# A change to a kernel

A Trainium2 kernel in Tile for eight cores. Each change is traced through the code before it is run; then its result is given, and at the end why.

## The reference

~~~python
import numpy as np
import jax
import jax.numpy as jnp
def _softmax(x, axis=-1):
    return jax.nn.softmax(x, axis=axis)
def _gelu(x):
    return jax.nn.gelu(x, approximate=True)
def _silu(x):
    return jax.nn.silu(x)
def _sigmoid(x):
    return jax.nn.sigmoid(x)
def _layernorm(x, axis=-1, eps=1e-05):
    m = jnp.mean(x, axis=axis, keepdims=True)
    v = jnp.var(x, axis=axis, keepdims=True)
    return (x - m) / jnp.sqrt(v + eps)
def _scatter_add(tgt, idx, src, axis=0):
    return tgt.at[idx].add(src)
def _segment_sum(src, seg, n):
    return jax.ops.segment_sum(src, seg, n)
kernel_name = 'mk_adj_ffn_d1_adj_r2_e3c1ee'
def setup_float32(seed: int=0):
    np.random.seed(seed)
    _w = jnp.asarray
    def _rec_inputs():
        import jax
        import jax.numpy as jnp
        _gk = jax.random.key(0)
        x = -0.0002928 + 1 * jax.random.normal(jax.random.fold_in(_gk, 1), (16, 512, 128), jnp.float32)
        _w = (1.0 + jnp.arange(512, dtype=jnp.float32)) ** (-0.5)
        _w = _w / _w.mean()
        _pij = jnp.clip(0.00390625 * _w[:, None] * _w[None, :], 0.0, 1.0)
        _a = jax.random.uniform(jax.random.fold_in(_gk, 2), (16, 512, 512)) < _pij
        _af = _a.astype(jnp.float32)
        _af = _af * jax.random.uniform(jax.random.fold_in(_gk, 3), (16, 512, 512), jnp.float32, 0.05, 0.999995)
        adj = _af
        return (x, adj)
    x, adj = _rec_inputs()
    def _L0_gnn_setup():
        import jax, jax.numpy as jnp
        import numpy as np
        B, N, D = (4, 2048, 128)
        DENSITY = 0.02
        key = jax.random.key(0)
        kx, ka1, ka2, kwt, kbt, kwh, kth = jax.random.split(key, 7)
        x = jax.random.normal(kx, (B, N, D), dtype=jnp.float32)
        mask = jax.random.uniform(ka1, (B, N, N)) < DENSITY
        vals = jax.random.uniform(ka2, (B, N, N), dtype=jnp.float32)
        adj = jnp.where(mask, vals, 0.0).astype(jnp.float32)
        s = 0.02
        W_t = s * jax.random.normal(kwt, (D, D), dtype=jnp.float32)
        b_t = s * jax.random.normal(kbt, (D,), dtype=jnp.float32)
        W_h = s * jax.random.normal(kwh, (D, D), dtype=jnp.float32)
        theta = s * jax.random.normal(kth, (D, D), dtype=jnp.float32)
        return {'x': x, 'adj': adj, 'W_t': W_t, 'b_t': b_t, 'W_h': W_h, 'theta': theta}
    _L0_gnn_all = _L0_gnn_setup()
    _L0_gnn_in = {k: v for k, v in _L0_gnn_all.items() if k in ('W_t', 'b_t', 'W_h', 'theta')}
    del _L0_gnn_all
    def _L0_ffn_setup():
        import jax, jax.numpy as jnp
        import numpy as np
        B, S, D, F, E, K = (8, 1024, 128, 512, 8, 2)
        key = jax.random.key(0)
        ks = jax.random.split(key, 10)
        s = 0.02
        return {'x': jax.random.normal(ks[0], (B, S, D), dtype=jnp.float32), 'Wr': jax.random.normal(ks[1], (D, E), dtype=jnp.float32) * s, 'W1s': jax.random.normal(ks[2], (D, F), dtype=jnp.float32) * s, 'b1s': jnp.zeros((F,), dtype=jnp.float32), 'W2s': jax.random.normal(ks[3], (F, D), dtype=jnp.float32) * s, 'b2s': jnp.zeros((D,), dtype=jnp.float32), 'W1p': jax.random.normal(ks[4], (E, D, F), dtype=jnp.float32) * s, 'b1p': jnp.zeros((E, F), dtype=jnp.float32), 'W2p': jax.random.normal(ks[5], (E, F, D), dtype=jnp.float32) * s, 'b2p': jnp.zeros((E, D), dtype=jnp.float32)}
    _L0_ffn_all = _L0_ffn_setup()
    _L0_ffn_in = {k: v for k, v in _L0_ffn_all.items() if k in ('Wr', 'W1s', 'b1s', 'W2s', 'b2s', 'W1p', 'b1p', 'W2p', 'b2p')}
    del _L0_ffn_all
    return {'x': x, 'adj': adj, 'L0_gnn_W_t': _L0_gnn_in['W_t'], 'L0_gnn_b_t': _L0_gnn_in['b_t'], 'L0_gnn_W_h': _L0_gnn_in['W_h'], 'L0_gnn_theta': _L0_gnn_in['theta'], 'L0_ffn_Wr': _L0_ffn_in['Wr'], 'L0_ffn_W1s': _L0_ffn_in['W1s'], 'L0_ffn_b1s': _L0_ffn_in['b1s'], 'L0_ffn_W2s': _L0_ffn_in['W2s'], 'L0_ffn_b2s': _L0_ffn_in['b2s'], 'L0_ffn_W1p': _L0_ffn_in['W1p'], 'L0_ffn_b1p': _L0_ffn_in['b1p'], 'L0_ffn_W2p': _L0_ffn_in['W2p'], 'L0_ffn_b2p': _L0_ffn_in['b2p']}
def reference_float32(x, adj, L0_gnn_W_t, L0_gnn_b_t, L0_gnn_W_h, L0_gnn_theta, L0_ffn_Wr, L0_ffn_W1s, L0_ffn_b1s, L0_ffn_W2s, L0_ffn_b2s, L0_ffn_W1p, L0_ffn_b1p, L0_ffn_W2p, L0_ffn_b2p):
    import jax
    import jax.numpy as jnp
    def _L0_gnn_ref(x, adj, W_t, b_t, W_h, theta):
        import jax, jax.numpy as jnp
        import numpy as np
        B, N, D = (4, 2048, 128)
        DENSITY = 0.02
        in_degrees = jnp.sum(adj, axis=-1)
        norm = jnp.power(in_degrees + 1e-06, -0.5)[..., None]
        f_hom = jnp.einsum('bnd,de->bne', x, theta) * norm
        f_hom = jnp.einsum('bnm,bmd->bnd', adj, f_hom) * norm
        f_het = jnp.einsum('bnd,de->bne', x, W_h)
        gate = jax.nn.sigmoid(jnp.einsum('bnd,de->bne', x, W_t) + b_t)
        out = gate * f_hom + (1.0 - gate) * f_het
        return jax.nn.elu(out)
    def _L0_ffn_ref(x, Wr, W1s, b1s, W2s, b2s, W1p, b1p, W2p, b2p):
        import jax, jax.numpy as jnp
        import numpy as np
        B, S, D, F, E, K = (8, 1024, 128, 512, 8, 2)
        gelu = lambda t: jax.nn.gelu(t, approximate=False)
        shared = gelu(x @ W1s + b1s) @ W2s + b2s
        rw = jax.nn.softmax(x @ Wr, axis=-1)
        topw, topi = jax.lax.top_k(rw, K)
        topw = topw / jnp.sum(topw, axis=-1, keepdims=True)
        mask = jnp.sum(jax.nn.one_hot(topi, E, dtype=topw.dtype) * topw[..., None], axis=-2)
        h = gelu(jnp.einsum('bsd,edf->bsef', x, W1p) + b1p)
        priv = jnp.einsum('bsef,efd->bsed', h, W2p) + b2p
        routed = jnp.einsum('bsed,bse->bsd', priv, mask)
        return shared + routed
    x = x + _L0_gnn_ref(_layernorm(x, axis=-1), adj, L0_gnn_W_t, L0_gnn_b_t, L0_gnn_W_h, L0_gnn_theta)
    x = x + _L0_ffn_ref(_layernorm(x, axis=-1), L0_ffn_Wr, L0_ffn_W1s, L0_ffn_b1s, L0_ffn_W2s, L0_ffn_b2s, L0_ffn_W1p, L0_ffn_b1p, L0_ffn_W2p, L0_ffn_b2p)
    return x
_drawn_inputs = setup_float32
def setup_float32(seed=0):
    import zlib
    import numpy as np
    out = dict(_drawn_inputs(seed))
    spreads = {'L0_ffn_b1s': (0.0, 0.8),
     'L0_ffn_b2s': (0.0, 0.8),
     'L0_ffn_b1p': (0.0, 0.8),
     'L0_ffn_b2p': (0.0, 2.0)}
    factors = {'L0_gnn_b_t': 5.716,
     'L0_gnn_W_h': 8.0,
     'L0_ffn_Wr': 8.0,
     'L0_ffn_W1s': 8.0,
     'L0_ffn_W2s': 8.0,
     'L0_ffn_W1p': 8.0,
     'L0_ffn_W2p': 8.0}
    for name, (base, spread) in spreads.items():
        noise = np.random.default_rng([zlib.crc32(name.encode()), seed]).standard_normal(out[name].shape)
        drawn = base * np.exp(spread * noise) if base else spread * noise
        out[name] = jnp.asarray(drawn.astype(out[name].dtype))
    for name, factor in factors.items():
        out[name] = (out[name] * factor).astype(out[name].dtype)
    return out
def setup_inputs():
    return {k: jnp.asarray(v).astype(jnp.bfloat16) for k, v in setup_float32(0).items()}
def reference(**inputs):
    out = reference_float32(**{k: v.astype(jnp.float32) for k, v in inputs.items()})
    return jax.tree.map(lambda v: v.astype(jnp.bfloat16), out)
~~~

## The kernel

This version passes the check below.

~~~python
from contextlib import ExitStack
import concourse.bass as bass
import concourse.tile as tile
from concourse import mybir
from concourse.masks import make_identity, make_upper_triangular
F32 = mybir.dt.float32
BF = mybir.dt.bfloat16
ACTF = mybir.ActivationFunctionType
OP = mybir.AluOpType
PE = mybir.EngineType.PE
C = 104
def input_shard_spec():
    ax = ("core_a", "core_b", "hbm")
    return {"x": (ax, None, None), "adj": (ax, None, None)}
def kernel(tc, ins, outs):
    nc = tc.nc
    out = outs[0]
    with ExitStack() as es:
        cst = es.enter_context(tc.tile_pool(name="cst", bufs=1))
        wrk = es.enter_context(tc.tile_pool(name="wrk", bufs=2))
        hp = es.enter_context(tc.tile_pool(name="hp", bufs=2))
        ps1 = es.enter_context(tc.psum_pool(name="ps1", bufs=4))
        ps2 = es.enter_context(tc.psum_pool(name="ps2", bufs=2))
        ones = cst.tile([128, 512], BF, name="ones")
        nc.vector.memset(ones[:], 1.0)
        ident = cst.tile([128, 128], BF, name="ident")
        make_identity(nc, ident[:])
        neghalf = cst.tile([128, 4], F32, name="neghalf")
        nc.vector.memset(neghalf[:], -0.5)
        eps = cst.tile([128, 2], F32, name="eps")
        nc.vector.memset(eps[:, 0:1], 1e-5)
        nc.vector.memset(eps[:, 1:2], 1e-6)
        upper = cst.tile([128, 128], BF, name="upper")
        make_upper_triangular(nc, upper[:], 1.0, diag=False)
        iota_i = cst.tile([128, C, 4], mybir.dt.int32, name="iota_i")
        nc.gpsimd.iota(iota_i[:], pattern=[[1, C], [0, 4]], base=0, channel_multiplier=0)
        iota = cst.tile([128, C, 4], BF, name="iota")
        nc.vector.tensor_copy(iota[:], iota_i[:])
        x_sb = cst.tile([128, 8, 128], BF, name="x_sb")
        adj_sb = cst.tile([128, 8, 512], BF, name="adj_sb")
        wg = cst.tile([128, 3, 128], BF, name="wg")
        bt = cst.tile([1, 128], BF, name="bt")
        wr = cst.tile([128, 8], BF, name="wr")
        wrl = cst.tile([128, 8], BF, name="wrl")
        wr2 = cst.tile([128, 16], BF, name="wr2")
        nc.gpsimd.memset(wr2[:], 0.0)
        b2 = cst.tile([128, 128], BF, name="b2")
        nc.gpsimd.memset(b2[:], 0.0)
        w1 = cst.tile([128, 9, 512], BF, name="w1")
        w1l = cst.tile([128, 9, 512], BF, name="w1l")
        w2 = cst.tile([128, 9, 4, 128], BF, name="w2")
        def load_x(b, eng):
            eng.dma_start(out=x_sb[:, b * 4:b * 4 + 4, :], in_=ins["x"][b].rearrange("(p i) d -> p i d", i=4))
        def load_adj(b, eng):
            eng.dma_start(out=adj_sb[:, b * 4:b * 4 + 4, :], in_=ins["adj"][b].rearrange("(p i) m -> p i m", i=4))
        load_x(0, nc.sync)
        load_x(1, nc.sync)
        load_adj(0, nc.sync)
        nc.scalar.dma_start(out=wg[:, 2, :], in_=ins["L0_gnn_theta"][:, :])
        load_adj(1, nc.sync)
        nc.scalar.dma_start(out=wg[:, 0, :], in_=ins["L0_gnn_W_t"][:, :])
        nc.scalar.dma_start(out=wg[:, 1, :], in_=ins["L0_gnn_W_h"][:, :])
        nc.scalar.dma_start(out=bt[:], in_=ins["L0_gnn_b_t"][:].rearrange("(o d) -> o d", o=1))
        nc.sync.dma_start(out=wr[:], in_=ins["L0_ffn_Wr"][:, :])
        nc.sync.dma_start(out=wrl[0:127, :], in_=ins["L0_ffn_Wr"][127:128, :].to_broadcast([127, 8]))
        nc.sync.dma_start(out=w1[0:127, 8, :], in_=ins["L0_ffn_W1s"][0:127, :])
        nc.sync.dma_start(out=w1l[0:127, 8, :], in_=ins["L0_ffn_W1s"][127:128, :].to_broadcast([127, 512]))
        nc.sync.dma_start(out=w1[127:128, 8, :], in_=ins["L0_ffn_b1s"][:].rearrange("(o f) -> o f", o=1))
        nc.sync.dma_start(out=w1[127:128, 0:8, :], in_=ins["L0_ffn_b1p"][:, :].rearrange("e (o f) -> o e f", o=1))
        for lo, hi in ((0, 2), (2, 8)):
            nc.sync.dma_start(out=w1[0:127, lo:hi, :], in_=ins["L0_ffn_W1p"][lo:hi, 0:127, :].rearrange("e d f -> d e f"))
            nc.sync.dma_start(out=w1l[0:127, lo:hi, :], in_=ins["L0_ffn_W1p"][lo:hi, 127:128, :].rearrange("e d f -> d e f").to_broadcast([127, hi - lo, 512]))
        nc.sync.dma_start(out=b2[8:16, :], in_=ins["L0_ffn_b2p"][:, :])
        nc.sync.dma_start(out=b2[16:17, :], in_=ins["L0_ffn_b2s"][:].rearrange("(o d) -> o d", o=1))
        nc.sync.dma_start(out=w2[:, 8, :, :], in_=ins["L0_ffn_W2s"][:, :].rearrange("(t p) d -> p t d", p=128))
        for lo, hi in ((0, 2), (2, 5), (5, 8)):
            nc.sync.dma_start(out=w2[:, lo:hi, :, :].rearrange("p e t d -> p (e t) d"), in_=ins["L0_ffn_W2p"][lo:hi].rearrange("e (t p) d -> p (e t) d", p=128))
        adjT = cst.tile([128, 2, 4, 512], BF, name="adjT")
        xn = cst.tile([128, 8, 128], BF, name="xn")
        xnT = cst.tile([128, 8, 128], BF, name="xnT")
        xn2 = cst.tile([128, 8, 128], BF, name="xn2")
        xn2T = cst.tile([128, 8, 128], BF, name="xn2T")
        x1 = cst.tile([128, 8, 128], F32, name="x1")
        nc.vector.memset(xn2[:, :, 127:128], 1.0)
        pmw = cst.tile([128, 8, 20], BF, name="pmw")
        nc.vector.memset(pmw[:], 1.0)
        maskT = cst.tile([128, 8, 128], BF, name="maskT")
        nc.gpsimd.memset(maskT[:], 0.0)
        iota_pi = cst.tile([128, 1], mybir.dt.int32, name="iota_pi")
        nc.gpsimd.iota(iota_pi[:], pattern=[[0, 1]], base=0, channel_multiplier=1)
        iota_p = cst.tile([128, 1], F32, name="iota_p")
        nc.vector.tensor_copy(iota_p[:], iota_pi[:])
        span_i = cst.tile([1, 2, 8, 8], mybir.dt.int32, name="span_i")
        nc.gpsimd.iota(span_i[:, 0], pattern=[[0, 8], [1, 8]], base=1, channel_multiplier=0)
        nc.gpsimd.iota(span_i[:, 1], pattern=[[0, 8], [-1, 8]], base=8, channel_multiplier=0)
        span = cst.tile([1, 2, 64], F32, name="span")
        nc.gpsimd.tensor_copy(span[:], span_i[:].rearrange("o k t e -> o k (t e)"))
        pmd = nc.dram_tensor("pmd", [4, 16, 256], BF)
        warm = ps2.tile([128, 512], F32, name="warm", tag="q")
        for _ in range(9):
            nc.tensor.matmul(warm[:], lhsT=ones[:, 0:128], rhs=ones[:], start=True, stop=True)
        rsd = cst.tile([128, 8], F32, name="rsd")
        nrm = cst.tile([128, 8], F32, name="nrm")
        hnrm = cst.tile([128, 8], F32, name="hnrm")
        st = cst.tile([128, 8, 6], F32, name="st")
        mv = cst.tile([128, 8, 2], F32, name="mv")
        vd = cst.tile([128, 8, 2], F32, name="vd")
        deg = cst.tile([128, 8], F32, name="deg")
        xm1 = cst.tile([128, 8, 128], F32, name="xm1")
        z = cst.tile([128, 8, 128], BF, name="z")
        tg = cst.tile([128, 8, 128], F32, name="tg")
        a2 = cst.tile([128, 8, 128], F32, name="a2")
        gh = cst.tile([128, 8, 128], F32, name="gh")
        oo = cst.tile([128, 8, 128], F32, name="oo")
        nm2 = cst.tile([128, 8], F32, name="nm2")
        junk = cst.tile([128, 1], F32, name="junk")
        rl = cst.tile([128, 8, 128], F32, name="rl")
        tp = cst.tile([128, 4, 128], F32, name="tp")
        ee = cst.tile([128, 8, 128], F32, name="ee")
        ppx = cst.tile([128, 8, 128], F32, name="ppx")
        st2 = cst.tile([128, 8, 6], F32, name="st2")
        mv2 = cst.tile([128, 8, 2], F32, name="mv2")
        ve2 = cst.tile([128, 8], F32, name="ve2")
        rs2 = cst.tile([128, 8], F32, name="rs2")
        V, S, G, T = nc.vector, nc.scalar, nc.gpsimd, nc.tensor
        hold = {}
        def stats(b):
            for t in range(b * 4, b * 4 + 4):
                V.bn_stats(out=st[:, t, :], in_=x_sb[:, t, :])
            for t in range(b * 4, b * 4 + 4):
                V.bn_aggr(out=mv[:, t, :], in_=st[:, t, :])
        def degrees(b):
            pd = ps1.tile([128, 4], F32, name="pd", tag="p")
            for i in range(4):
                for mt in range(4):
                    T.matmul(pd[:, i:i + 1], lhsT=adjT[:, b, mt, i * 128:(i + 1) * 128], rhs=ones[:, 0:1], start=(mt == 0), stop=(mt == 3))
            hold["pd", b] = pd
        def apply_v(t):
            V.tensor_scalar(out=xn[:, t, :], in0=x_sb[:, t, :], scalar1=mv[:, t, 0:1], scalar2=rsd[:, t:t + 1], op0=OP.subtract, op1=OP.mult)
        def apply_g(t):
            G.tensor_scalar(out=xn[:, t, :], in0=x_sb[:, t, :], scalar1=mv[:, t, 0:1], scalar2=rsd[:, t:t + 1], op0=OP.subtract, op1=OP.mult)
        def less1(b):
            for t in range(b * 4, b * 4 + 4):
                G.tensor_scalar(out=xm1[:, t, :], in0=x_sb[:, t, :], scalar1=1.0, scalar2=-1.0, op0=OP.mult, op1=OP.add)
        def adj_t(b, mt):
            pa = ps1.tile([128, 4, 128], BF, name="pa", tag="p")
            for i in range(4):
                T.transpose(pa[:, i, :], adj_sb[:, b * 4 + i, mt::4], ident[:])
            hold["pa", b, mt] = pa
        def adj_t1(mts):
            if "pa1" not in hold:
                pa1 = ps2.tile([128, 4, 4, 128], BF, name="pa1", tag="q")
                hold["pa1"] = pa1
            for mt in mts:
                for i in range(4):
                    T.transpose(hold["pa1"][:, mt, i, :], adj_sb[:, 4 + i, mt::4], ident[:])
        def adj_c1(lo, hi):
            S.copy(adjT[:, 1, lo:hi, :], hold["pa1"][:, lo:hi].rearrange("p m i n -> p m (i n)"))
        def adj_c(b, mt, eng):
            src = hold["pa", b, mt][:].rearrange("p i n -> p (i n)")
            if eng is S:
                S.copy(adjT[:, b, mt, :], src)
            else:
                V.tensor_copy(adjT[:, b, mt, :], src)
        def trans(src, dst, t0, nt, eng):
            pt = ps1.tile([128, nt, 128], BF, name="pt", tag="p")
            for i in range(nt):
                T.transpose(pt[:, i, :], src[:, t0 + i, :], ident[:])
            if eng is S:
                S.copy(dst[:, t0:t0 + nt, :], pt[:])
            else:
                V.tensor_copy(dst[:, t0:t0 + nt, :], pt[:])
        def hom(b):
            pz = ps1.tile([128, 4, 128], F32, name="pz", tag="p")
            for i in range(4):
                T.matmul(pz[:, i, :], lhsT=xnT[:, b * 4 + i, :], rhs=wg[:, 2, :], start=True, stop=True)
            hold["pz", b] = pz
        def zscale(b, eng):
            t0 = b * 4
            if eng is V:
                V.tensor_tensor(out=z[:, t0:t0 + 4, :], in0=hold["pz", b][:], in1=nrm[:, t0:t0 + 4].unsqueeze(2).to_broadcast([128, 4, 128]), op=OP.mult)
            else:
                for i in range(4):
                    S.mul(z[:, t0 + i, :], hold["pz", b][:, i, :], nrm[:, t0 + i:t0 + i + 1])
        def gates(b):
            pth = ps2.tile([128, 4, 256], F32, name="pth", tag="q")
            for i in range(4):
                T.matmul(pth[:, i, :], lhsT=xnT[:, b * 4 + i, :], rhs=wg[:, 0:2, :].rearrange("p k d -> p (k d)"), start=True, stop=False)
                T.matmul(pth[:, i, 0:128], lhsT=ones[0:1, 0:128], rhs=bt[:], start=False, stop=True)
            hold["pth", b] = pth
        def tanh_g(b):
            S.activation(tg[:, b * 4:b * 4 + 4, :], hold["pth", b][:, :, 0:128], ACTF.Tanh, scale=0.5)
        def het(b):
            V.scalar_tensor_tensor(out=a2[:, b * 4:b * 4 + 4, :], in0=tg[:, b * 4:b * 4 + 4, :], scalar=1.0, in1=hold["pth", b][:, :, 128:256], op0=OP.subtract, op1=OP.mult)
        def het_g(b):
            s = slice(b * 4, b * 4 + 4)
            S.copy(hs[:], hold["pth", b][:, :, 128:256])
            G.tensor_tensor(out=a2[:, s, :], in0=tg[:, s, :], in1=hs[:], op=OP.mult)
            G.tensor_tensor(out=a2[:, s, :], in0=a2[:, s, :], in1=hs[:], op=OP.subtract)
        def heat(n):
            if "heat" not in hold:
                hold["heat"] = ps2.tile([128, 512], F32, name="heat", tag="q")
            for _ in range(n):
                T.matmul(hold["heat"][:], lhsT=ones[:, 0:128], rhs=ones[:], start=True, stop=True)
        def agg(b, h):
            ph = ps1.tile([128, 2, 128], F32, name="ph", tag="p")
            for i in range(2):
                n0 = (h * 2 + i) * 128
                for mt in range(4):
                    T.matmul(ph[:, i, :], lhsT=adjT[:, b, mt, n0:n0 + 128], rhs=z[:, b * 4 + mt, :], start=(mt == 0), stop=(mt == 3))
            hold["ph", b, h] = ph
        def half(b, h):
            return slice(b * 4 + h * 2, b * 4 + h * 2 + 2)
        def gain(t):
            G.tensor_scalar(out=tp[:, t - 4, :], in0=tg[:, t, :], scalar1=1.0, scalar2=hnrm[:, t:t + 1], op0=OP.add, op1=OP.mult)
        def mix(b, h):
            s = half(b, h)
            if b:
                V.tensor_tensor(out=gh[:, s, :], in0=tp[:, h * 2:h * 2 + 2, :], in1=hold["ph", b, h][:], op=OP.mult)
                return
            V.scalar_tensor_tensor(out=gh[:, s, :], in0=tg[:, s, :], scalar=1.0, in1=hold["ph", b, h][:], op0=OP.add, op1=OP.mult)
        def osum(b, h):
            s = half(b, h)
            if b:
                G.tensor_tensor(out=oo[:, s, :], in0=gh[:, s, :], in1=a2[:, s, :], op=OP.add)
                return
            for t in range(s.start, s.stop):
                V.scalar_tensor_tensor(out=oo[:, t, :], in0=gh[:, t, :], scalar=hnrm[:, t:t + 1], in1=a2[:, t, :], op0=OP.mult, op1=OP.add)
        def neg(b, h):
            s = half(b, h)
            if b == 0:
                V.tensor_scalar(out=gh[:, s, :], in0=oo[:, s, :], scalar1=0.0, scalar2=-1.0, op0=OP.min, op1=OP.mult)
            else:
                S.activation(gh[:, s, :], oo[:, s, :], ACTF.Relu, scale=-1.0)
        def expo(b, h):
            s = half(b, h)
            S.activation(ee[:, s, :], gh[:, s, :], ACTF.Exp, scale=-1.0)
        def relux(b, h):
            s = half(b, h)
            S.activation(rl[:, s, :], oo[:, s, :], ACTF.Relu)
            G.tensor_tensor(out=ppx[:, s, :], in0=rl[:, s, :], in1=xm1[:, s, :], op=OP.add)
        def resid(b, h):
            s = half(b, h)
            V.tensor_tensor(out=x1[:, s, :], in0=ee[:, s, :], in1=ppx[:, s, :], op=OP.add)
        def stats2(b, h):
            s = half(b, h)
            for t in range(s.start, s.stop):
                V.bn_stats(out=st2[:, t, :], in_=x1[:, t, :])
            for t in range(s.start, s.stop):
                V.bn_aggr(out=mv2[:, t, :], in_=st2[:, t, :])
            V.tensor_scalar(out=ve2[:, s], in0=mv2[:, s, 1], scalar1=1e-5, scalar2=None, op0=OP.add)
            G.tensor_tensor(out=rs2[:, s], in0=ve2[:, s], in1=neghalf[:, 0:2], op=OP.pow)
        def apply2(b, h):
            t = half(b, h).start
            V.scalar_tensor_tensor(out=nm2[:, t:t + 1], in0=mv2[:, t, 0:1], scalar=-1.0, in1=rs2[:, t:t + 1], op0=OP.mult, op1=OP.mult)
            V.tensor_scalar(out=xn2[:, t + 1, 0:127], in0=x1[:, t + 1, 0:127], scalar1=mv2[:, t + 1, 0:1], scalar2=rs2[:, t + 1:t + 2], op0=OP.subtract, op1=OP.mult)
            S.activation(xn2[:, t, 0:127], x1[:, t, 0:127], ACTF.Identity, bias=nm2[:, t:t + 1], scale=rs2[:, t:t + 1])
        def trans2(b, h):
            trans(xn2, xn2T, b * 4 + h * 2, 2, V)
        def wsub(e):
            V.tensor_tensor(out=w1[0:127, e, :], in0=w1[0:127, e, :], in1=w1l[0:127, e, :], op=OP.subtract)
        wrf = cst.tile([128, 8], F32, name="wrf")
        def wsub_g(e):
            G.tensor_tensor(out=w1[0:127, e, :], in0=w1[0:127, e, :], in1=w1l[0:127, e, :], op=OP.subtract)
        def wrsub():
            G.tensor_tensor(out=wrf[0:127, :], in0=wr[0:127, :], in1=wrl[0:127, :], op=OP.subtract)
            G.tensor_copy(wr2[0:127, 0:8], wrf[0:127, :])
            G.tensor_tensor(out=wr2[0:127, 8:16], in0=wrf[0:127, :], in1=wr2[0:127, 0:8], op=OP.subtract)
        lgs = cst.tile([128, 8, 8], F32, name="lgs")
        selb = cst.tile([128, 8, 8], BF, name="selb")
        ovf = cst.tile([128, 8, 8], BF, name="ovf")
        st_ = [cst.tile([128, 16 * C + 96], BF, name=f"slot{k}") for k in range(2)]
        hhs = [cst.tile([128, 8 * C + 24], BF, name=f"hh{k}") for k in range(4)]
        for k in range(2):
            nc.gpsimd.memset(st_[k][:, 16 * C:], 0.0)
        for k in range(4):
            nc.gpsimd.memset(hhs[k][:, 8 * C:], 0.0)
        xgs = [cst.tile([128, 8, C], BF, name=f"xg{k}") for k in range(2)]
        pts = [cst.tile([128, 8, 256], BF, name=f"pts{k}") for k in range(2)]
        pmb = [cst.tile([128, 16, 256], BF, name=f"pmb{k}") for k in range(3)]
        ys = [cst.tile([128, 8, 128], BF, name=f"ys{k}") for k in range(2)]
        for k in range(2):
            nc.gpsimd.memset(ys[k][:], 0.0)
        def route_a(g, ng=1):
            t0, nt = g * 2, ng * 2
            pl = ps1.tile([128, nt, 16], F32, name="pl", tag="p")
            for i in range(nt):
                T.matmul(pl[:, i, :], lhsT=xn2T[:, t0 + i, :], rhs=wr2[:], start=True, stop=True)
            lo = wrk.tile([128, nt, 8], F32, name=f"lo{ng}")
            V.tensor_copy(lo[:], pl[:, :, 8:16])
            V.tensor_tensor(out=lgs[:, t0:t0 + nt, :], in0=pl[:, :, 0:8], in1=lo[:], op=OP.add)
        def route_b(g, ng=1):
            t0, nt = g * 2, ng * 2
            lg = lgs[:, t0:t0 + nt, :]
            top = wrk.tile([128, nt, 8], F32, name=f"top{ng}")
            for i in range(nt):
                V.max(out=top[:, i, :], in_=lgs[:, t0 + i, :])
            V.tensor_tensor(out=selb[:, t0:t0 + nt, :], in0=lg, in1=top[:, :, 1:2].to_broadcast([128, nt, 8]), op=OP.is_ge)
            sm = wrk.tile([128, nt, 1], F32, name=f"sm{ng}")
            V.tensor_tensor(out=sm[:], in0=top[:, :, 0:1], in1=top[:, :, 1:2], op=OP.add)
            dl = wrk.tile([128, nt, 8], F32, name=f"dl{ng}")
            V.scalar_tensor_tensor(out=dl[:], in0=sm[:].to_broadcast([128, nt, 8]), scalar=-0.5, in1=lg, op0=OP.mult, op1=OP.add)
            hold["dl", g] = dl
        def route_t(g, ng=1):
            td = wrk.tile([128, ng * 2, 8], F32, name=f"td{ng}")
            S.activation(td[:], hold["dl", g][:], ACTF.Tanh)
            hold["td", g] = td
        def route_p(g, ng=1):
            t0, nt = g * 2, ng * 2
            s = slice(t0, t0 + nt)
            pq = ps1.tile([128, nt, 8], F32, name="pq", tag="p")
            for i in range(0, nt, 2):
                T.matmul(pq[:, i, :], lhsT=upper[:], rhs=selb[:, t0 + i, :], start=True, stop=True)
                T.matmul(pq[:, i + 1, :], lhsT=upper[:], rhs=selb[:, t0 + i + 1, :], start=True, stop=False)
                T.matmul(pq[:, i + 1, :], lhsT=ones[:, 0:128], rhs=selb[:, t0 + i, :], start=False, stop=True)
            off = wrk.tile([128, nt, 8], F32, name=f"off{ng}")
            V.tensor_scalar(out=off[:], in0=selb[:, s, :], scalar1=-1000.0, scalar2=1000.0, op0=OP.mult, op1=OP.add)
            V.tensor_tensor(out=pmw[:, s, 0:8], in0=pq[:], in1=off[:], op=OP.add)
        def over(g, ng=1):
            s = slice(g * 2, (g + ng) * 2)
            V.scalar_tensor_tensor(out=ovf[:, s, :], in0=pmw[:, s, 0:8], scalar=float(C), in1=selb[:, s, :], op0=OP.is_ge, op1=OP.mult)
        def count():
            pf = ps1.tile([1, 64], F32, name="pf", tag="p")
            T.matmul(pf[:], lhsT=ones[:, 0:1], rhs=ovf[:].rearrange("p t e -> p (t e)"), start=True, stop=True)
            hold["pf"] = pf
        def extent():
            pf = hold["pf"]
            novs = cst.tile([1, 2, 64], F32, name="novs")
            V.scalar_tensor_tensor(out=novs[:], in0=pf[:].unsqueeze(1).to_broadcast([1, 2, 64]), scalar=1.0, in1=span[:], op0=OP.min, op1=OP.mult)
            nov = cst.tile([1, 2], F32, name="nov")
            V.tensor_reduce(out=nov[:], in_=novs[:], axis=mybir.AxisListType.X, op=OP.max)
            novi = cst.tile([1, 2], mybir.dt.int32, name="novi")
            V.tensor_copy(novi[:], nov[:])
            hold["novi"] = novi
            hold["regs"] = nc.alloc_registers("nov")
        def load_n(eng):
            eng.reg_load(hold["regs"][eng.engine], hold["novi"][0:1, 0:1])
        def spill():
            n = nc.snap(hold["regs"], min_val=0, max_val=8, donate=True)
            with tc.If(n > 0, preferred_fallthrough_block=False):
                wov = cst.tile([128, 8, 8], F32, name="wov")
                V.tensor_tensor(out=wov[:], in0=ovf[:], in1=pmw[:, :, 8:16], op=OP.mult)
                sp = cst.tile([128, 8, 128], F32, name="sp")
                V.memset(sp[:], 0.0)
                back = nc.values_load(hold["novi"][0:1, 1:2], min_val=1, max_val=8)
                with tc.For_i(8 - back, n, hint_engines=()) as e:
                    hd = hp.tile([128, 4, 1024], BF, name="hd")
                    for ft in range(4):
                        phh = ps2.tile([128, 2, 512], F32, name="phh", tag="q")
                        for c in range(2):
                            T.matmul(phh[:, c, :], lhsT=w1[:, bass.ds(e, 1), ft * 128:(ft + 1) * 128].squeeze(1), rhs=xn2T[:, c * 4:c * 4 + 4, :].rearrange("p i n -> p (i n)"), start=True, stop=True)
                        S.activation(hd[:, ft, :], phh[:].rearrange("p c n -> p (c n)"), ACTF.Gelu)
                    for c in range(2):
                        py = ps1.tile([128, 4, 128], F32, name="pyd", tag="p")
                        for i in range(4):
                            t = c * 4 + i
                            for ft in range(4):
                                T.matmul(py[:, i, :], lhsT=hd[:, ft, t * 128:(t + 1) * 128], rhs=w2[:, bass.ds(e, 1), ft, :].squeeze(1), start=(ft == 0), stop=(ft == 3))
                        for i in range(4):
                            t = c * 4 + i
                            V.scalar_tensor_tensor(out=sp[:, t, :], in0=py[:, i, :], scalar=wov[:, t, bass.ds(e, 1)], in1=sp[:, t, :], op0=OP.mult, op1=OP.add)
                V.tensor_tensor(out=acc[:], in0=acc[:], in1=sp[:], op=OP.add)
        def route_c(g, ng=1):
            t0, nt = g * 2, ng * 2
            wv = wrk.tile([128, nt, 8], F32, name=f"wv{ng}")
            V.tensor_scalar(out=wv[:], in0=hold["td", g][:], scalar1=0.5, scalar2=0.5, op0=OP.mult, op1=OP.add)
            V.tensor_tensor(out=pmw[:, t0:t0 + nt, 8:16], in0=wv[:], in1=selb[:, t0:t0 + nt, :], op=OP.mult)
        def sgen(g):
            for t in range(2):
                V.tensor_tensor(out=st_[g % 2][:, t * 8 * C:(t + 1) * 8 * C].rearrange("p (q c e) -> p q c e", q=2, e=4), in0=iota[:].unsqueeze(1).to_broadcast([128, 2, C, 4]), in1=pmw[:, g * 2 + t, 0:8].rearrange("p (h e) -> p h e", e=4).unsqueeze(2).to_broadcast([128, 2, C, 4]), op=OP.is_equal)
        def gather(g, hf, eng=None):
            xg = ps1.tile([128, C, 4], F32, name="xg", tag="p")
            for t in range(2):
                T.matmul(xg[:].rearrange("p c e -> p (c e)"), lhsT=xn2[:, g * 2 + t, :], rhs=st_[g % 2][:, (t * 2 + hf) * 4 * C:(t * 2 + hf + 1) * 4 * C], start=(t == 0), stop=(t == 1))
            if eng is V:
                V.tensor_copy(xgs[g % 2][:, hf * 4:hf * 4 + 4, :], xg[:].rearrange("p c e -> p e c"))
            else:
                S.copy(xgs[g % 2][:, hf * 4:hf * 4 + 4, :], xg[:].rearrange("p c e -> p e c"))
        def spread(g, eng=None):
            pp = ps1.tile([17, 2, 128], BF, name="pp", tag="p")
            for t in range(2):
                T.transpose(pp[:, t, :], pmw[:, g * 2 + t, 0:17], ident[:])
            if eng is S:
                S.copy(maskT[0:17, g * 2:g * 2 + 2, :], pp[:])
            else:
                V.tensor_copy(maskT[0:17, g * 2:g * 2 + 2, :], pp[:])
            nc.sync.dma_start(out=pmd[g], in_=maskT[0:16, g * 2:g * 2 + 2, :].rearrange("e t n -> e (t n)"))
            nc.sync.dma_start(out=pmb[g % 3][:].rearrange("p e n -> p (e n)"), in_=pmd[g:g + 1].rearrange("o e n -> o (e n)").to_broadcast([128, 4096]))
        def tpose(g, h, eng):
            s = slice(h * 4, h * 4 + 4)
            V.tensor_scalar(out=pts[g % 2][:, s, :], in0=pmb[g % 3][:, s, :], scalar1=iota_p[:, 0:1], scalar2=None, op0=OP.is_equal)
            eng.tensor_tensor(out=pts[g % 2][:, s, :], in0=pts[g % 2][:, s, :], in1=pmb[g % 3][:, 8 + h * 4:12 + h * 4, :], op=OP.mult)
        def em1(g, p):
            phh = ps2.tile([128, 2, 512], F32, name="phh", tag="q")
            for k in range(2):
                for ft in range(4):
                    T.matmul(phh[:, k, ft * C:(ft + 1) * C], lhsT=w1[:, 2 * p + k, ft * 128:(ft + 1) * 128], rhs=xgs[g % 2][:, 2 * p + k, :], start=True, stop=True)
            hh = hhs[(g * 4 + p) % 4]
            S.activation(hh[:, 0:8 * C].rearrange("p (k n) -> p k n", k=2), phh[:, :, 0:4 * C], ACTF.Gelu)
        def em2(g, p):
            hh = hhs[(g * 4 + p) % 4]
            py = ps1.tile([128, 2, 128], F32, name="py", tag="p")
            for k in range(2):
                for ft in range(4):
                    T.matmul(py[:, k, :], lhsT=hh[:, (k * 4 + ft) * C:(k * 4 + ft) * C + 128], rhs=w2[:, 2 * p + k, ft, :], start=(ft == 0), stop=(ft == 3))
            V.tensor_copy(ys[g % 2][0:C, 2 * p:2 * p + 2, :], py[0:C])
        def scat(g):
            po = ps1.tile([128, 2, 128], F32, name="po", tag="p")
            for t in range(2):
                T.matmul(po[:, t, :], lhsT=maskT[:, g * 2 + t, :], rhs=b2[:], start=True, stop=False)
                for e in range(8):
                    T.matmul(po[:, t, :], lhsT=pts[g % 2][:, e, t * 128:(t + 1) * 128], rhs=ys[g % 2][:, e, :], start=False, stop=(e == 7))
            V.tensor_tensor(out=fin[g][:], in0=po[:], in1=acc[:, g * 2:g * 2 + 2, :], op=OP.add)
        acc = x1
        fin = [cst.tile([128, 2, 128], BF, name=f"fin{g}") for g in range(4)]
        every = [cst.tile([128, 8, 256], BF, name=f"every{g}") for g in range(4)]
        def shm1(b, fp, act=True):
            if fp == 0:
                hold["hsh", b] = hp.tile([128, 4, 512], BF, name="hsh")
            phh = ps2.tile([128, 2, 512], F32, name="phh", tag="q")
            for k in range(2):
                ft = fp * 2 + k
                T.matmul(phh[:, k, :], lhsT=w1[:, 8, ft * 128:(ft + 1) * 128], rhs=xn2T[:, b * 4:b * 4 + 4, :].rearrange("p i n -> p (i n)"), start=True, stop=True)
            hold["phs", b, fp] = phh
            if act:
                shm1_a(b, fp)
        def shm1_a(b, fp):
            S.activation(hold["hsh", b][:, fp * 2:fp * 2 + 2, :], hold["phs", b, fp][:], ACTF.Gelu)
        def shm2(b, h):
            hsh = hold["hsh", b]
            py = ps1.tile([128, 2, 128], F32, name="pys", tag="p")
            for i in range(2):
                n0 = (h * 2 + i) * 128
                for ft in range(4):
                    T.matmul(py[:, i, :], lhsT=hsh[:, ft, n0:n0 + 128], rhs=w2[:, 8, ft, :], start=(ft == 0), stop=(ft == 3))
            s = half(b, h)
            V.tensor_tensor(out=acc[:, s, :], in0=py[:], in1=acc[:, s, :], op=OP.add)
        def ship(pieces):
            cut = [(g, slice(lo, hi)) for g, lo, hi in pieces]
            with tc.collective(replica_groups=[list(range(8))], shared_outs=[every[g][p] for g, p in cut], sems=len(cut)) as cc:
                incs = []
                for (g, p), recv in zip(cut, cc.sems):
                    incs.append(cc.remote_dma_broadcast_einops(every[g][p], fin[g][p].rearrange("p t d -> p (t d)"), remote_sem=recv, repeat="R p f -> S p R f"))
                for (g, p), recv, inc in zip(cut, cc.sems, incs):
                    cc.wait_inc(recv, inc, acquire=[every[g][p]])
            for k, (g, p) in enumerate(cut):
                b, g0 = g // 2, g % 2
                eng = nc.scalar if g == 3 and p.start else nc.sync
                eng.dma_start(out=out[:, :, :].rearrange("(r b) (p i) d -> b p r (i d)", i=4, b=2)[b, p, :, g0 * 256:g0 * 256 + 256], in_=every[g][p])
        es.enter_context(tc.manual_schedule(engines={PE, mybir.EngineType.Activation, mybir.EngineType.DVE, mybir.EngineType.Pool}))
        stats(0)
        stats(1)
        S.activation(vd[:, :, 0], mv[:, :, 1], ACTF.Sqrt, bias=eps[:, 0:1])
        for mt in range(4):
            adj_t(0, mt)
        for mt in range(3):
            adj_c(0, mt, S)
        S.mul(wg[:, 1, :], wg[:, 1, :], -0.5)
        V.reciprocal(out=rsd[:], in_=vd[:, :, 0])
        for t in range(4):
            apply_v(t)
        for t in range(4, 8):
            apply_g(t)
        less1(0)
        less1(1)
        wrsub()
        adj_c(0, 3, V)
        trans(xn, xnT, 0, 4, V)
        adj_t1([0])
        degrees(0)
        hom(0)
        gates(0)
        adj_t1([1, 2, 3])
        S.activation(vd[:, 0:4, 1], hold["pd", 0][:], ACTF.Sqrt, bias=eps[:, 1:2])
        V.reciprocal(out=nrm[:, 0:4], in_=vd[:, 0:4, 1])
        V.tensor_scalar(out=hnrm[:, 0:4], in0=nrm[:, 0:4], scalar1=0.5, scalar2=None, op0=OP.mult)
        zscale(0, V)
        wsub(8)
        wsub(0)
        tanh_g(0)
        agg(0, 0)
        agg(0, 1)
        het(0)
        wsub(1)
        trans(xn, xnT, 4, 4, V)
        adj_c1(0, 2)
        adj_c1(2, 4)
        mix(0, 0)
        osum(0, 0)
        neg(0, 0)
        mix(0, 1)
        osum(0, 1)
        neg(0, 1)
        heat(2)
        hom(1)
        degrees(1)
        gates(1)
        S.activation(vd[:, 4:8, 1], hold["pd", 1][:], ACTF.Identity, bias=eps[:, 1:2])
        G.tensor_tensor(out=nrm[:, 4:8], in0=vd[:, 4:8, 1], in1=neghalf[:], op=OP.pow)
        expo(0, 0)
        relux(0, 0)
        G.tensor_scalar(out=hnrm[:, 4:8], in0=nrm[:, 4:8], scalar1=0.5, scalar2=0.0, op0=OP.mult, op1=OP.add)
        tanh_g(1)
        expo(0, 1)
        relux(0, 1)
        zscale(1, S)
        heat(4)
        agg(1, 0)
        agg(1, 1)
        heat(3)
        resid(0, 0)
        stats2(0, 0)
        gain(4)
        gain(5)
        resid(0, 1)
        stats2(0, 1)
        gain(6)
        gain(7)
        apply2(0, 0)
        het(1)
        mix(1, 0)
        trans2(0, 0)
        heat(2)
        osum(1, 0)
        apply2(0, 1)
        mix(1, 1)
        route_a(0)
        osum(1, 1)
        heat(1)
        trans2(0, 1)
        neg(1, 0)
        relux(1, 0)
        expo(1, 0)
        neg(1, 1)
        relux(1, 1)
        expo(1, 1)
        route_b(0)
        route_t(0)
        S.activation(junk[:], eps[:, 0:1], ACTF.Gelu)
        shm1(0, 0, act=False)
        for e in range(2, 5):
            wsub_g(e)
        route_p(0)
        sgen(0)
        route_c(0)
        route_a(1)
        heat(3)
        gather(0, 0, V)
        shm1_a(0, 0)
        gather(0, 1)
        resid(1, 0)
        stats2(1, 0)
        em1(0, 0)
        route_b(1)
        spread(0, S)
        shm1(0, 1)
        route_t(1)
        wsub_g(5)
        resid(1, 1)
        stats2(1, 1)
        wsub_g(6)
        wsub_g(7)
        route_p(1)
        em1(0, 1)
        apply2(1, 0)
        em2(0, 0)
        sgen(1)
        shm2(0, 0)
        em1(0, 2)
        apply2(1, 1)
        em2(0, 1)
        gather(1, 0, V)
        gather(1, 1)
        trans2(1, 0)
        trans2(1, 1)
        route_c(1)
        em1(0, 3)
        route_a(2, 2)
        spread(1, S)
        route_b(2, 2)
        em2(0, 2)
        em1(1, 0)
        route_t(2, 2)
        shm2(0, 1)
        em1(1, 1)
        route_p(2, 2)
        over(0, 4)
        em2(0, 3)
        sgen(2)
        em1(1, 2)
        count()
        em2(1, 0)
        route_c(2, 2)
        extent()
        shm1(1, 0)
        em2(1, 1)
        tpose(0, 0, G)
        tpose(0, 1, G)
        em1(1, 3)
        spread(2, S)
        spread(3, S)
        gather(2, 0)
        gather(2, 1)
        em2(1, 2)
        for eng in (S, G, nc.sync, T, V):
            load_n(eng)
        spill()
        sgen(3)
        tpose(1, 0, V)
        tpose(1, 1, V)
        em1(2, 0)
        em2(1, 3)
        shm1(1, 1)
        em1(2, 1)
        scat(0)
        em2(2, 0)
        scat(1)
        ship([(0, 0, 128), (1, 0, 128)])
        shm2(1, 0)
        gather(3, 0)
        gather(3, 1)
        em1(2, 2)
        em2(2, 1)
        tpose(2, 0, V)
        shm2(1, 1)
        em1(2, 3)
        em2(2, 2)
        tpose(2, 1, V)
        em1(3, 0)
        em2(2, 3)
        em1(3, 1)
        tpose(3, 0, V)
        scat(2)
        em2(3, 0)
        em1(3, 2)
        em2(3, 1)
        tpose(3, 1, V)
        em1(3, 3)
        em2(3, 2)
        em2(3, 3)
        scat(3)
        ship([(2, 0, 128), (3, 0, 64), (3, 64, 128)])
~~~

## The check

Each version is built for the chip and then run in the instruction-level simulator with its race detector on. The run must end, and the outputs must be finite and agree with the reference within bounds. A version can fail by a data race, a semaphore race, a deadlock, NaN or inf, wrong values, a read of memory that it has not written, or a refusal by the build. The simulator fills memory that was never written with NaN and refuses most reads of bytes that still belong to an earlier tile. Tile gives a tile its slot at its first write; tiles of one tag take their slots in the order in which the code first writes them, while other ready work may be reordered; a deadlock over slots is found when the kernel is built.

## Change 1, to the kernel above

~~~diff
--- before.py
+++ after.py
@@ -585,20 +585,20 @@
         em1(1, 1)
         route_p(2, 2)
         over(0, 4)
+        route_c(2, 2)
         em2(0, 3)
         sgen(2)
         em1(1, 2)
+        spread(2, S)
+        spread(3, S)
         count()
+        tpose(0, 0, G)
         em2(1, 0)
-        route_c(2, 2)
+        tpose(0, 1, G)
         extent()
         shm1(1, 0)
         em2(1, 1)
-        tpose(0, 0, G)
-        tpose(0, 1, G)
         em1(1, 3)
-        spread(2, S)
-        spread(3, S)
         gather(2, 0)
         gather(2, 1)
         em2(1, 2)
@@ -606,36 +606,36 @@
             load_n(eng)
         spill()
         sgen(3)
-        tpose(1, 0, V)
-        tpose(1, 1, V)
+        tpose(1, 0, G)
         em1(2, 0)
         em2(1, 3)
+        tpose(1, 1, V)
         shm1(1, 1)
         em1(2, 1)
+        gather(3, 0)
+        gather(3, 1)
         scat(0)
+        em1(2, 2)
         em2(2, 0)
+        em1(2, 3)
         scat(1)
         ship([(0, 0, 128), (1, 0, 128)])
-        shm2(1, 0)
-        gather(3, 0)
-        gather(3, 1)
-        em1(2, 2)
         em2(2, 1)
-        tpose(2, 0, V)
-        shm2(1, 1)
-        em1(2, 3)
+        tpose(2, 0, G)
+        em1(3, 0)
         em2(2, 2)
         tpose(2, 1, V)
-        em1(3, 0)
+        em1(3, 1)
         em2(2, 3)
-        em1(3, 1)
-        tpose(3, 0, V)
+        shm2(1, 0)
+        tpose(3, 0, G)
+        em1(3, 2)
         scat(2)
         em2(3, 0)
-        em1(3, 2)
+        em1(3, 3)
         em2(3, 1)
+        shm2(1, 1)
         tpose(3, 1, V)
-        em1(3, 3)
         em2(3, 2)
         em2(3, 3)
         scat(3)
~~~

### Trace

1. Hunk 1: `route_c(2, 2)` moves up behind `over(0, 4)` (pmw columns 8:16, t 4..7). `spread(2, S)` and `spread(3, S)` move up in front of `count()` (tag "p", maskT, pmd, pmb[2], pmb[0]). `tpose(0, 0, G)` and `tpose(0, 1, G)` now stand behind `count()` and `em2(1, 0)` (pts[0], pmb[0]). Hunk 2: some tpose calls go from V to G, `gather(3, *)` moves ahead of `scat(0)`, em1/em2 of groups 2 and 3 interleave differently (hhs, ys, xgs), and `shm2(1, *)` moves later (acc).

2. route_c(2,2). It reads `hold["td", 2]` from `route_t(2, 2)` and selb from `route_b(2, 2)`; both calls stand earlier. It writes `pmw[:, 4:8, 8:16]`. `over` reads only columns 0:8, so the move does not disturb it. Spread 2 and 3 transpose `pmw[:, g * 2 + t, 0:17]`: columns 0:8 come from `route_p(2, 2)`, 8:16 from this route_c, and 16 from the memset. All are written first.

3. Does spread(3) meet a live buffer? maskT columns 6:8 and pmd[3] belong to group 3 alone. The last DMA is `out=pmb[g % 3][:]...`. The list is `for k in range(3)`, so g = 0, 1, 2, 3 give slots 0, 1, 2, 0. Spread(3) writes pmb[0], the slot that spread(0) filled.

4. Who reads pmb[0] for group 0? `tpose(0, h)`: `in0=pmb[g % 3][:, s, :]` for the positions, and `in1=pmb[g % 3][:, 8 + h * 4:12 + h * 4, :]` for the weights. In the earlier code both calls came before spread(3), so the DMA had to wait for those reads. Now the order is spread(0), spread(1), spread(2), spread(3), count, tpose(0,0), em2(1,0), tpose(0,1). No read of group 0's content remains between spread(0) and spread(3).

5. Could the read still get the old bytes? The pmb tiles are tracked by their accesses, so tpose(0) comes to depend on the latest preceding write, which is spread(3)'s DMA, and waits for its semaphore. That makes it ordered, not a race: spread(3)'s write follows spread(0)'s write by tracked order too. tpose(0,0) and tpose(0,1) both see group 3's 16×256 rows.

6. Consequence: pts[0] holds the one-hot slot matrix times the weights of tokens in tiles t = 6, 7. `scat(0)` multiplies it with ys[0], the expert outputs gathered for tokens of tiles 0, 1 with their own positions. Token n of group 0 thus receives the rows at group 3's slots, from experts chosen by another token. The bias term is right, since maskT[:, 0:2] is separate. pmb[0] is full of finite values; padding rows at or above C in ys are zeros. So fin[0] is finite and wrong by about the routed term, with W1p and W2p scaled by 8. That is far from rounding size.

7. hhs slots: em1(2,2) writes hhs[2] after em2(1,2), and em1(2,3) writes hhs[3] after em2(1,3). em1(3,0) follows em2(2,0), em1(3,1) follows em2(2,1), em1(3,2) follows em2(2,2), em1(3,3) follows em2(2,3). Each reader comes first.

8. ys and pts: em2(2,0) writes ys[0] after scat(0); em2(3,0) writes ys[1] after scat(1). tpose(2,0) on pts[0] follows scat(0), and tpose(3,0) on pts[1] follows scat(1). tpose(3) reads pmb[0], which does hold group 3. gather(3) overwrites xgs[1] after em1(1,3), and reads the slot of sgen(3).

9. acc: shm2(1,0) adds to tiles 4, 5 before scat(2), and shm2(1,1) to tiles 6, 7 before scat(3). Both hsh halves exist from shm1(1,0) and shm1(1,1).

10. PSUM tags: is any "p" tile held over four newer ones? pf is written in count and read in extent with only em2(1,0)'s py between. All others are evacuated inside their call, and the q tiles likewise, so program order on the four engines makes progress. The G multiply in tpose takes bf16 SBUF operands only, which respects the rule in the Trainium skill's PSUM page that GpSimd has no PSUM access.

11. Weighing: nothing refuses the build or blocks, and no unwritten bytes are read. The overwritten pmb[0] is certain on every schedule, because the code order itself places the group 3 write ahead of the group 0 read. The forecast is finite outputs, wrong for tiles 0 and 1 of every core.

Verdict before the run: it gives wrong values (chance of passing: 3 in 100).

### Result

The version gave wrong values.

~~~text
AssertionError: relative error 1.204977e-01 > 2e-2
assert 0.12049768524650536 < 0.02
~~~

## Trying a fix

Steps 3 to 6 already found this fault: `spread(3, S)` refills `pmb[0]` before either `tpose(0, ...)` reads it, so relative error 1.204977e-01 against 2e-2 is the misrouted part of `fin[0]`. With three `pmb` tiles a repair must put both reads first; a fourth `pmb` tile would need 8192 more bytes per partition.

~~~diff
--- before.py
+++ after.py
@@ -591,9 +591,9 @@
         em1(1, 2)
         spread(2, S)
-        spread(3, S)
         count()
         tpose(0, 0, G)
         em2(1, 0)
         tpose(0, 1, G)
+        spread(3, S)
         extent()
         shm1(1, 0)
~~~

Both halves of group 0 are now read before the group 3 DMA, which must wait for those reads; `tpose(3, ...)` still comes much later. `spread(2, S)` keeps its early place in `pmb[2]`. In PSUM, `pf` now sees only `py` and `pp` before `extent()`, within four slots. The hhs, ys, xgs and pts orders of steps 7 and 8 hold. A second fault hidden in the reordered tail is the remaining risk, and a small one. Chance of passing: 93 in 100.

The patched version passed the check.

The pass confirms the cure: both reads of group 0's rows now precede group 3's refill in the code. The patched version was not run on a chip. It gives up part of the move of `spread(3, S)`, which still stands ahead of `extent()` but whose DMA again waits for `tpose(0, 1, G)`; `spread(2, S)` and the other moves stay. The pass covers the moves together and tests no hunk alone.

## Why change 1 failed

The rule comes from the code: three `pmb` tiles indexed `g % 3` serve four groups, and Tile orders a read after the latest write that the code places before it. Before the change, both tposes of group 0 stood ahead of `spread(3, S)`, so the refill waited for them. Well-ordered accesses raise no race here. A chip would be harmed as well: the kernel as ordered computes the wrong product.

The trace in hindsight. The forecast was right. Step 3 decided it with the slots "0, 1, 2, 0", and steps 4 and 5 followed it to the stale reader and showed why it is ordered. The pairs of steps 7 to 9 hold on recount. Step 10's "All others are evacuated inside their call" is false: `pa`, `pd`, `pz`, `ph`, `pth`, `pa1` and the tile of `shm1(0, 0, act=False)` are read in later calls, and `warm` and `heat` are never read, though all in lines that the change leaves alone. The run reached the comparison of values, so no PSUM slot blocked it. The patched version's pass shows that the remaining moves, with `spread(3, S)` back behind the tposes, are not blocked either.

To carry over. When a hand-indexed ring of buffers (`g % 3`) is filled earlier or read later in the code, list for each slot the last reader of the old group and check that it still stands ahead of the next fill; Tile's ordering keeps such a swap free of races but not correct.
